# A change to a kernel

A Trainium2 kernel in raw Bass. Each change is traced through the code before it is run; then its result is given, and at the end why.

## The inputs

From the reference program:

~~~python
kernel_name = 'mk_gnn_resnorm_d2_gnn_r8_6a9ec3'
~~~

The reference program's inputs, by name, type and shape:

~~~text
x: float32 [6250, 128]
src: int32 [100000]
dst: int32 [100000]
edge_attr_2: float32 [100000, 2]
edge_attr_8: float32 [100000, 8]
L0_gnn_Wq: float32 [128, 128]
L0_gnn_bq: float32 [128]
L0_gnn_Wk: float32 [128, 128]
L0_gnn_bk: float32 [128]
L0_gnn_Wv: float32 [128, 128]
L0_gnn_bv: float32 [128]
L0_gnn_Wo: float32 [128, 128]
L0_gnn_bo: float32 [128]
L1_gnn_eW1: float32 [258, 128]
L1_gnn_eb1: float32 [128]
L1_gnn_eW2: float32 [128, 128]
L1_gnn_eb2: float32 [128]
L1_gnn_nW1: float32 [256, 128]
L1_gnn_nb1: float32 [128]
L1_gnn_nW2: float32 [128, 128]
L1_gnn_nb2: float32 [128]
~~~

## The kernel

This version passes the check below. Parts that the changes do not touch are left out, as marked.

~~~python
from contextlib import ExitStack
import concourse.bass as bass
from concourse import mybir
ALU = mybir.AluOpType
ACT = mybir.ActivationFunctionType
AX_X = mybir.AxisListType.X
F32 = mybir.dt.float32
BF16 = mybir.dt.bfloat16
I32 = mybir.dt.int32
P = 128
N = 6250
E = 100000
# ... lines 13 to 15 left out
NW = -(-N // P)
NP = NW * P
LAST = N - (NW - 1) * P
ET = 784
LASTE = E - (P - 1) * ET
G = 4
NT = -(-(E // P + NW) // (2 * G)) * 2 * G
SLOTS = NT * P
PAIRS = NT // (2 * G)
R = 16
C_ATTR, C_DST, C_SL, C_ID = 8, 10, 11, 12
WC = NW + 1
NOSLOT = float(1 << 27)
CHUNKS = P // H
CT = NT // CHUNKS
LINE = CT * P
ACC = 4
AROWS = NP + P
ZC = 10
BIG = float(2 ** 100)
EPS = 1e-5
MARK = 1.1
# ... lines 38 to 43 stand in the diff
    return [stack.enter_context(nc.semaphore(n)) for n in names.split()]
class Epoch(ExitStack):
    def __init__(self):
        super().__init__()
# ... lines 48 to 52 left out
def wait_count(eng, sem, count):
    if not isinstance(count, int) or count > 0:
        eng.wait_ge(sem, count)
def constants(c):
    nc, k = c.nc, c.stack
    sb = lambda n, s, d: k.enter_context(nc.sbuf_tensor(n, s, d))
# ... lines 59 to 64 left out
    c.win = {"src": sb("win_src", [1, NT], I32)}
# ... lines 66 to 70 left out
    (s_set, s_lane) = semaphores(nc, c.sems, "const_set lane_number")
    with ExitStack() as t:
        ii = t.enter_context(nc.sbuf_tensor("iota_int", [P, P], I32))
        li = t.enter_context(nc.sbuf_tensor("lane_int", [P, 1], I32))
# ... lines 75 to 108 left out
def load_edges(c, a, e):
    nc = c.nc
    s_def, s_ids, s_win, s_lane = semaphores(nc, c.sems, "defaults_set ids_in window_of lane_of")
    c.s_rfill, c.s_azero = semaphores(nc, c.stack, "records_filled sums_zeroed")
    s_zero, s_rcopy = semaphores(nc, c.sems, "fill_zeroed record_parts")
    e.s_in, e.s_tail = semaphores(nc, c.stack, "edges_in tails_set")
    tail = slice(P - 32, P)
    with nc.Block() as block:
        @block.gpsimd
        def _(pool):
            pool.memset(e.ids["src"][tail, LASTE:ET], NW * P).then_inc(s_def, 1)
            pool.memset(e.ids["dst"][tail, LASTE:ET], 0).then_inc(s_def, 1)
            pool.memset(e.attr[tail, LASTE * 2:ET * 2], 0.0).then_inc(e.s_tail, 1)
# ... lines 122 to 165 left out
def each_pair(eng, step, lead=0, lag=0):
    for i in range(-lead, 2):
        for b in range(2):
            step(i, b)
    with eng.Fori(2, IT // 2 - 2) as i:
        for b in range(2):
            step(i, b)
    for i in range(IT // 2 - 2, IT // 2 + lag):
        for b in range(2):
            step(i, b)
# ... lines 176 to 179 left out
def count_nodes(c, e):
    nc = c.nc
    s_win, s_lane, s_mm, s_step, s_turn, s_past, s_row, s_cnt, s_pre = semaphores(
        nc, c.sems, "count_windows count_lanes counted base_step ends_turned tile_past tile_windows "
        "node_counts nodes_before")
    s_z, s_f, s_io, s_rec = semaphores(nc, c.sems, "zero_set float_masks tile_iota record_attrs")
    with ExitStack() as t:
        sb = lambda n, s, d: t.enter_context(nc.sbuf_tensor(n, s, d))
# ... lines 188 to 207 left out
        with nc.Block() as block:
# ... lines 209 to 214 left out
            def _(pool):
                pool.memset(zero[:, :], 0.0).then_inc(s_z, 1)
                pool.memset(endc[:, :], 1e9).then_inc(s_z, 1)
# ... lines 218 to 220 left out
                pool.memset(e.start[:, NW:WC], NOSLOT).then_inc(s_z, 1)
            @block.scalar
            def _(act):
                act.activation(onef[:, :], c.ones[:, :], ACT.Copy).then_inc(s_f, 1)
                act.activation(trif[:, :], c.tri[:, :], ACT.Copy).then_inc(s_f, 1)
                act.wait_ge(e.s_in, 64)
                act.activation(e.rec[:, :, 0:H], e.mask[:, :].rearrange("p (t h) -> p t h", h=H), ACT.Copy).then_inc(s_rec, 1)
                act.activation(e.rec[:, :, C_ATTR:C_ATTR + 2], e.attr[:, :].rearrange("p (t h) -> p t h", h=2),
                               ACT.Copy).then_inc(s_rec, 1)
            @block.vector
            def _(dve):
# ... lines 232 to 242 left out
                dve.wait_ge(s_mm, IT + 1)
                dve.tensor_copy(hist[:, :], ps_c[:, 0:NW]).then_inc(s_cnt, 1)
                dve.wait_ge(s_pre, 1)
                step(dve.tensor_scalar(cnti[:, :], ps_n[:, 0:NW], float(P - 1), None, ALU.add))
# ... lines 247 to 250 left out
                step(dve.tensor_scalar(base[:, :], til[:, :], float(P), None, ALU.mult))
                dve.tensor_tensor(e.start[:, 0:NW], ps_n[:, 256:256 + NW], base[:, :], ALU.add)
                dve.wait_ge(s_turn, 1)
                dve.wait_ge(s_z, 3)
# ... lines 255 to 257 left out
                for j in range(2):
                    dve.wait_ge(s_row, j + 1)
                    dve.tensor_scalar(c.win["src"][0:1, j * HT:(j + 1) * HT], ps_w[j][0:1, 0:HT], float(NW - 1), None,
                                      ALU.min)
            @block.tensor
            def _(pe):
                pe.wait_ge(s_z, 1)
                pe.wait_ge(s_f, 2)
# ... lines 266 to 274 left out
                each_pair(pe, count)
# ... lines 276 to 280 left out
                pe.transpose(ps_e[0:NW, 0:P], ends[:, :], c.ident[:, :]).then_inc(s_turn, 1)
                for j in range(2):
                    pe.wait_ge(s_past, 1)
                    pe.matmul(ps_w[j][:, 0:HT], c.ones[:, :], past[:, j * HT:(j + 1) * HT],
                              start=True, stop=True).then_inc(s_row, 1)
# ... lines 286 to 294 stand in the diff
        nc, c.sems, "x_in k_out w_in qkv_bias place_parts qkv_ready qv_read k_read")
    with ExitStack() as t:
        sb = lambda n, s, d: t.enter_context(nc.sbuf_tensor(n, s, d))
        ohl = sb("place_oh", [P, 2, P, PG], BF16)
        ohw = sb("place_ohw", [P, 2, PG, WC], BF16)
# ... lines 300 to 304 left out
        slot = sb("slot", [P, PG], F32)
        sloti = sb("sloti", [P, PG], I32)
        tile = sb("slot_tile_16", [P, PG], I32)
        mul = sb("slot_mul", [P, PG], I32)
# ... lines 309 to 316 stand in the diff
        bk = sb("b_qkv_rows", [P, 3 * F], BF16)
        xt = sb("xt", [P, P], F32)
        kt = sb("k_rows", [P, F], F32)
        pst = t.enter_context(nc.psum_tensor("ps_place_t", [P, PG * P], BF16))
# ... lines 321 to 325 left out
        with nc.Block() as block:
            @block.sync
            def _(sp):
                for j, (m, v) in enumerate((("WqT", "bq"), ("WkT", "bk"), ("WvT", "bv"))):
                    sp.dma_start(w[:, j * F:(j + 1) * F], a[m]).then_inc(s_w, 16)
                    sp.dma_start(bias[:, j * F:(j + 1) * F], row_vector(a[v], F)).then_inc(s_w, 16)
                def load(win, cols=P):
                    wait_count(sp, s_mm, win)
                    sp.dma_start(xt[:, 0:cols], a["xT"][:, bass.ds(win * P, cols)]).then_inc(s_x, 16)
                def store(win):
                    sp.wait_ge(s_k, win + 1)
                    sp.dma_start(c.k_dram[bass.ds(win * P, P), :], kt[:, :]).then_inc(s_kout, 16)
# ... lines 338 to 351 left out
            def _(dve):
# ... lines 353 to 383 left out
                def finish(i, b):
# ... lines 385 to 388 left out
                    ahead, half, there = pair_at(i, b, 2)
                    if there:
                        windows(ahead, half)
                    dve.tensor_reduce(slot[:, :], own[:, :, :], AX_X, ALU.add).then_inc(s_red, 1)
                    dve.wait_ge(s_red, g + 1)
                    dve.tensor_copy(sloti[:, :], slot[:, :]).then_inc(s_int, 1)
# ... lines 395 to 399 left out
                    dve.scalar_tensor_tensor(out=lane[:, :], in0=tile[:, :], scalar=-float(P // CHUNKS), in1=slot[:, :],
                                             op0=ALU.mult, op1=ALU.add).then_inc(s_lane, 1)
                    dve.wait_ge(s_mul, g + 1)
                    dve.tensor_scalar(chunk[:, :], mul[:, :], 20, None, ALU.arith_shift_right).then_inc(s_chunk, 1)
                    dve.wait_ge(s_lane, g + 1)
                    dve.scalar_tensor_tensor(out=line[:, :], in0=lane[:, :], scalar=float(NT), in1=tile[:, :],
# ... lines 406 to 413 stand in the diff
                        at, half, there = pair_at(i, b, by)
                        if there:
                            work(at, half)
                    if isinstance(i, int) and i == -1:
# ... lines 418 to 420 left out
                def bias_rows_of_qkv():
                    dve.wait_ge(s_w, 96)
# ... lines 423 to 437 left out
                each_pair(dve, step, lead=1)
            @block.scalar
            def _(act):
                def turned(i, b):
                    g = 2 * i + b
                    act.wait_ge(s_tr, g + 1)
                    wait_count(act, s_slots, g - 1)
                    act.activation(lt[:, b].rearrange("p k n -> p (k n)"), pst[:, :], ACT.Copy).then_inc(s_lt, 1)
                def window(win):
                    act.wait_ge(s_mm, win + 1)
                    cols = bass.ds(win * F, F)
# ... lines 449 to 451 left out
                    act.activation(kt[:, :], psx[:, F:2 * F], ACT.Copy).then_inc(s_k, 1)
                def step(i, b):
                    if b == 0 and (not isinstance(i, int) or 0 <= i < NW):
                        window(i)
                    later, half, there = pair_at(i, b, 2)
# ... lines 457 to 460 left out
            def _(pe):
                def project(win):
                    pe.wait_ge(s_w, 96)
# ... lines 464 to 466 left out
                    wait_count(pe, s_k, win)
                    pe.matmul(psx[:, 0:3 * F], c.ones[:, :], bk[:, :], start=True, stop=False)
                    pe.matmul(psx[:, 0:3 * F], xt[:, :], w[:, :], start=False, stop=True).then_inc(s_mm, 1)
                def turn(i, b):
# ... lines 471 to 475 left out
                    ins.then_inc(s_tr, 1)
# ... lines 477 to 503 left out
                def step(i, b):
                    here = pair_at(i, b, 0)[2]
                    ahead, half, any_ahead = pair_at(i, b, 1)
                    later, later_half, any_later = pair_at(i, b, 2)
                    if any_ahead:
                        count(ahead, half)
                        gram(ahead, half)
# ... lines 511 to 513 left out
                        project(i)
                    if any_later:
                        turn(later, later_half)
                each_pair(pe, step, lead=1)
# ... lines 518 to 540 stand in the diff
LB = -(-NT // P)
RING = 4
def each_group(eng, step, lead=0, lag=0, groups=NG, rings=1):
    for g in range(-lead, rings * RING):
        step(g, g % RING)
    with eng.Fori(rings, groups // RING - 1) as i:
        for r in range(RING):
            step(RING * i + r, r)
    for g in range(groups - RING, groups + lag):
        step(g, g % RING)
def group_at(g, r, by, groups=NG):
    there = not isinstance(g, int) or 0 <= g + by < groups
    return g + by, (r + by) % RING, there
def ring_count(g, r, each):
    return (g - r + RING) * (each // RING)
def load_windows(eng, c, regs, side, g, n=1):
    eng.reg_load(regs[:n * G], c.win[side][0:1, bass.ds(g * G, n * G)])
    return [eng.snap(r, min_val=0, max_val=NW - 1) for r in regs[:n * G]]
def lane_onehot(dve, c, t0, n, out):
    return dve.tensor_tensor(out, c.iotab[:, :, 0:n], c.lane[:, bass.ds(t0, n)].unsqueeze(1).to_broadcast([P, P, n]),
                             ALU.is_equal)
# ... lines 562 to 568 stand in the diff
        with nc.Block() as block:
            @block.sync
            def _(sp):
                for j in range(LB):
                    t0, n = j * P, min(P, NT - j * P)
                    sp.dma_start(c.rec[:, t0:t0 + n, :].rearrange("p t r -> p (t r)"),
                                 c.rec_dram[:, t0 * R:(t0 + n) * R]).then_inc(s_r[j], 16)
                for j in range(LB):
                    t0, n = j * P, min(P, NT - j * P)
                    sp.wait_ge(s_row, j + 1)
                    sp.dma_start(c.lanes_dram[t0:t0 + n, :], rows[0:n, j, :]).then_inc(s_out, 16)
                sp.wait_ge(s_out, 16 * LB)
            @block.vector
            def _(dve):
                for j in range(LB):
# ... lines 584 to 589 stand in the diff
                    t0, n = j * P, min(P, NT - j * P)
                    pe.wait_ge(s_l, j + 1)
                    wait_count(pe, s_row, j - 1)
                    pe.transpose(ps[j % 2][0:n, 0:P], c.lane[:, t0:t0 + n], c.identb[:, :]).then_inc(s_t, 1)
            @block.scalar
            def _(act):
                for j in range(LB):
                    n = min(P, NT - j * P)
                    act.wait_ge(s_t, j + 1)
                    act.activation(rows[0:n, j, :], ps[j % 2][0:n, 0:P], ACT.Copy).then_inc(s_row, 1)
def lanes_of(c, t0, n):
    flat = c.lanes_dram.rearrange("t n -> (t n)")
# ... lines 602 to 610 stand in the diff
    s_turn, s_init = semaphores(nc, c.sems, "sc_gather_turn sc_init")
    s_fid, s_new, s_pen, s_own, s_trail, s_lead = semaphores(
        nc, c.sems, "sc_first_id sc_new_node sc_penalty sc_first_only sc_trailing sc_leading")
    SG = 2 * G
    GH = SG * H
    NS = NT // SG
    with ExitStack() as t:
# ... lines 618 to 624 stand in the diff
        block_sc = sb("sc_block", [P, 2, P], F32)
        block_id = sb("sc_block_ids", [P, 2, P], F32)
        new = sb("sc_new", [P, P], F32)
        own = sb("sc_own", [P, P], F32)
# ... lines 629 to 631 left out
        with nc.Block() as block:
            @block.sync
            def _(sp):
                def lanes(g, r):
                    wait_count(sp, s_oht, g - 1)
                    sp.dma_start(lane_rows[:, r % 2, :], lanes_of(c, g * SG, SG)).then_inc(s_lr[r % 2], 16)
                each_group(sp, lanes, rings=2, groups=NS)
            @block.gpsimd
            def _(pool):
# ... lines 641 to 664 stand in the diff
                def one_hots(g, r):
                    dve.wait_ge(s_lr[r % 2], (g - r) * 8 + 16 * (r // 2 + 1))
                    wait_count(dve, s_q, g - 1)
                    dve.tensor_scalar(oht[:, r % 2].rearrange("p k n -> p (k n)"), lane_rows[:, r % 2, :], c.pid[:, 0:1],
                                      None, ALU.is_equal).then_inc(s_oht, 1)
                def ids(g, r):
                    if r % 2 == 0:
                        wait_count(dve, s_idt, g - 2)
                        dve.tensor_copy(block_id[:, r // 2].rearrange("p (c h) -> p c h", h=H),
                                        c.rec[:, bass.ds(g * SG, CHUNKS), C_ID].unsqueeze(2).to_broadcast([P, CHUNKS, H])
                                        ).then_inc(s_ids, 2)
                flat = dot[:, :, :].rearrange("p k h -> p (k h)")
                def product(g, r):
                    dve.wait_ge(s_q, g + 1)
                    dve.wait_ge(s_k[r], ring_count(g, r, 16 * SG))
                    dve.tensor_tensor(prod[:, :], psq[r % 2][:, :], kg[:, r, :], ALU.mult).then_inc(s_prod, 1)
                def dots(g, r):
                    dve.wait_ge(s_prod, g + 1)
                    dve.tensor_reduce(flat, prod[:, :].rearrange("p (j d) -> p j d", d=D), AX_X,
                                      ALU.add).then_inc(s_dot, 1)
                def add_mask(g, r):
                    dve.wait_ge(s_dot, g + 1)
                    if r % 2 == 0:
                        wait_count(dve, s_line, g - 2)
                    dve.tensor_tensor(block_sc[:, r // 2, r % 2 * GH:(r % 2 + 1) * GH].rearrange("p (k h) -> p k h", h=H),
                                      dot[:, :, :], c.rec[:, bass.ds(g * SG, SG), 0:H], ALU.add).then_inc(s_sc, 1)
                def breaks(g, r):
                    if r % 2 == 0:
                        return
                    dve.wait_ge(s_idk, g + 1)
# ... lines 695 to 697 left out
                    cols = bass.ds((g - 1) * GH, P)
# ... lines 699 to 705 left out
                    dve.wait_ge(s_kept, g + 1)
# ... lines 707 to 713 left out
                    dve.tensor_reduce(c.lead[:, bass.ds(g - 1, 1)], own[:, :], AX_X, ALU.max).then_inc(s_lead, 2)
                def step(g, r):
                    for by, work in ((0, product), (2, one_hots), (0, dots), (0, ids), (-2, breaks),
                                     (0, add_mask)):
                        at, slot, there = group_at(g, r, by, NS)
# ... lines 719 to 722 left out
            def _(act):
                def lines(g, r):
                    if r % 2 == 0:
                        return
                    act.wait_ge(s_line, g + 1)
                    act.activation(c.sc[:, bass.ds((g - 1) * GH, P)], psl[:, 0:P], ACT.Copy).then_inc(s_kept, 2)
                    act.wait_ge(s_idt, g + 1)
                    wait_count(act, s_steps, g - 1)
                    if not (isinstance(g, int) and g == 1):
                        act.activation(c.idt[:, 0:1], c.idt[:, P:P + 1], ACT.Copy).then_inc(s_shift, 2)
                        act.wait_ge(s_shift, g - 1)
                    act.activation(c.idt[:, 1:P + 1], psi[:, 0:P], ACT.Copy).then_inc(s_idk, 2)
                each_group(act, lines, rings=2, groups=NS)
            @block.tensor
            def _(pe):
                def queries(g, r):
                    b = r % 2
                    win = load_windows(pe, c, c.pe_regs, "src", 2 * g, 2)
                    pe.wait_ge(s_oht, g + 1)
                    wait_count(pe, s_prod, g - 1)
# ... lines 743 to 755 left out
                def step(g, r):
                    for by, work in ((1, queries), (-1, lines)):
                        at, slot, there = group_at(g, r, by, NS)
# ... lines 759 to 761 left out
def softmax(c):
    nc = c.nc
    names = ("sm_step sm_masks sm_cols sm_shifted sm_heads sm_spread sm_less sm_exp sm_sum")
    (s_step, s_mask, s_col, s_shift, s_head, s_spread, s_less, s_exp, s_sum) = semaphores(
        nc, c.sems, names)
    QUARTERS = 4
    QL = LINE // QUARTERS
    with ExitStack() as t:
        sb = lambda n, s, d: t.enter_context(nc.sbuf_tensor(n, s, d))
# ... lines 771 to 783 left out
        lead = sb("sm_lead", [P, 1], F32)
# ... lines 785 to 790 left out
        with nc.Block() as block:
            @block.vector
            def _(dve):
# ... lines 794 to 844 left out
                back, after = top[:, ::-1], pen[:, 1:LINE + 1][:, ::-1]
# ... lines 846 to 885 left out
def weigh(c):
# ... lines 887 to 889 left out
    (s_oh, s_tr, s_oht, s_v, s_dst, s_away, s_row, s_same, s_con, s_mrg, s_first, s_pick, s_idx, s_out) = semaphores(
        nc, c.sems, names)
    s_sent = semaphores(nc, c.stack, "we_sent0 we_sent1 we_sent2 we_sent3")
    s_turn, s_added, s_pad = semaphores(nc, c.sems, "we_scatter_turn we_sum_free we_padded")
    s_inv, s_weight, s_first_turned, s_kept = semaphores(
# ... lines 895 to 898 left out
    with ExitStack() as t:
        sb = lambda n, s, d: t.enter_context(nc.sbuf_tensor(n, s, d))
# ... lines 901 to 908 left out
        idx = sb("we_idx", [P, RING, G], I32)
# ... lines 910 to 917 left out
        with nc.Block() as block:
# ... lines 919 to 933 left out
            def _(dve):
# ... lines 935 to 945 left out
                def front(g, r):
                    wait_count(dve, s_tr, g - 1)
                    rec = c.rec[:, bass.ds(g * G, G), :]
# ... lines 949 to 978 left out
                def index(g, r):
                    b = r % 2
                    dve.wait_ge(s_pick, g + 1)
                    for k in range(G):
                        wait_count(dve, s_sent[k], 16 * (g - RING + 1))
                    dve.tensor_scalar(idx[:, r, :], pick[:, b, :], c.trash[:, 0:1], None, ALU.add).then_inc(s_idx, 1)
                def step(g, r):
                    for by, work in ((-2, test), (-1, alike), (-2, choose), (2, front), (-2, index), (-1, weighed),
                                     (3, divide), (4, inverse)):
                        at, slot, there = group_at(g, r, by)
# ... lines 989 to 994 left out
            def _(act):
# ... lines 996 to 1010 left out
                def step(g, r):
                    for by, work in ((0, turned), (-2, leave)):
                        at, slot, there = group_at(g, r, by)
# ... lines 1014 to 1019 left out
            def _(pe):
# ... lines 1021 to 1060 left out
                def step(g, r):
                    for by, work in ((1, turn), (0, values), (-1, merge), (0, rows_of)):
                        at, slot, there = group_at(g, r, by)
# ... lines 1064 to 1069 left out
def each_batch(eng, step, lead=0, lag=0):
# ... lines 1071 to 1083 left out
    for by, work in works:
# ... lines 1085 to 1093 left out
def middle(c, a):
# ... lines 1095 to 1098 left out
     s_ab, s_b, s_part, s_rest) = semaphores(nc, c.sems, names)
# ... lines 1100 to 1107 left out
    with ExitStack() as t:
        sb = lambda n, s, d: t.enter_context(nc.sbuf_tensor(n, s, d))
# ... lines 1110 to 1145 left out
        with nc.Block() as block:
# ... lines 1147 to 1187 left out
            def _(dve):
# ... lines 1189 to 1248 left out
                def attribute(i):
                    def work(g, b, m):
# ... lines 1251 to 1299 left out
            def _(act):
# ... lines 1301 to 1311 left out
                def destination_half(g, b, m):
                    wait_count(act, s_bo[b], 16 * (g // 2))
                    act.activation(bt[:, b, 0:m, :].rearrange("p w f -> p (w f)"), psb[b][:, 0:m * F],
                                   ACT.Copy).then_inc(s_b, 1)
                def later_part(j):
                    def work(g, b, m):
# ... lines 1318 to 1320 left out
                def sums_in(g, b, m):
                    act.wait_ge(s_tr, g + 1)
                    wait_count(act, s_o, g - 1)
# ... lines 1324 to 1331 left out
            def _(pe):
                def turn(g, b, m):
                    pe.wait_ge(s_sum, 3 * g + 3)
# ... lines 1335 to 1337 left out
                    ins.then_inc(s_tr, 1)
                def project(g, b, m):
                    if g == 0:
                        pe.wait_ge(s_w, 48)
# ... lines 1342 to 1349 left out
                    ins.then_inc(s_o, 1)
# ... lines 1351 to 1356 left out
                def halves(g, b, m):
                    pe.wait_ge(s_x1t, g + 1)
                    wait_count(pe, s_rest, 2 * (g - 2) + 1)
                    wait_count(pe, s_b, g - 1)
                    for k in range(m):
                        x = c.x1t[:, (g * BW + k) * P:(g * BW + k + 1) * P]
                        pe.matmul(psa[b][:, k * F:(k + 1) * F], x, w1[:, 0:F], start=True, stop=True)
                        ins = pe.matmul(psb[b][:, k * F:(k + 1) * F], x, w1[:, F:2 * F], start=True, stop=True)
                    ins.then_inc(s_ab, 1)
                for step in range(-2, BATCHES + 1):
# ... lines 1367 to 1375 stand in the diff
    s_turn, s_ones = semaphores(nc, c.sems, "ed_gather_turn ed_ones_set")
    K = 9 * 2 * G
    GP = G * P
    with ExitStack() as t:
        sb = lambda n, s, d: t.enter_context(nc.sbuf_tensor(n, s, d))
        parts, wc = c.attr_parts, c.attr_weights
        w2 = sb("w_2", [P, F], F32)
        b2 = sb("b_2", [P, F], F32)
# ... lines 1384 to 1393 stand in the diff
        ef = sb("ed_efs", [P, 2, G, F], F32)
        pst = t.enter_context(nc.psum_tensor("ps_ed_oht", [P, 1024], BF16))
        psz = [t.enter_context(nc.psum_tensor(f"ps_z{b}", [P, 512], F32)) for b in range(2)]
        pso = [t.enter_context(nc.psum_tensor(f"ps_ed_o{b}", [P, 512], F32)) for b in range(2)]
        pss = [t.enter_context(nc.psum_tensor(f"ps_ed_s{b}", [P, 512], F32)) for b in range(2)]
        with nc.Block() as block:
            @block.sync
            def _(sp):
                sp.dma_start(w2[:, :], a["eW2"]).then_inc(s_w, 16)
                sp.dma_start(b2[:, :], row_vector(a["eb2"], F)).then_inc(s_w, 16)
                def lanes(g, r):
                    if r % 2 == 0:
                        wait_count(sp, s_oht, g - 2)
                        sp.dma_start(lane_rows[:, r // 2, :], lanes_of(c, g * G, 2 * G)).then_inc(s_lr[r // 2], 16)
                each_group(sp, lanes, rings=2)
            @block.gpsimd
            def _(pool):
# ... lines 1411 to 1430 stand in the diff
                    dve.tensor_scalar(oht[:, r].rearrange("p k n -> p (k n)"),
                                      lane_rows[:, r // 2, r % 2 * GP:(r % 2 + 1) * GP], c.pid[:, 0:1], None,
                                      ALU.is_equal).then_inc(s_oht, 1)
                    wait_count(dve, s_tr, g - RING + 1)
                    dve.tensor_copy(attr[:, r, 0:K].rearrange("p (j x) -> p j x", j=3),
                                    parts[:, bass.ds(g * 6 * G, 6 * G)].unsqueeze(1).to_broadcast([P, 3, 6 * G])
                                    ).then_inc(s_at, 1)
                def by_edges(g, r):
                    wait_count(dve, s_sum, g - RING + 1)
                    dve.tensor_tensor(ohf[:, r], c.iota[:, :].unsqueeze(1).to_broadcast([P, G, P]),
                                      c.lane[:, bass.ds(g * G, G)].unsqueeze(2).to_broadcast([P, G, P]),
                                      ALU.is_equal).then_inc(s_ohf, 1)
                def back(g, r):
                    win = load_windows(dve, c, c.dve_regs, "src", g)
                    dve.wait_ge(s_sum, g + 1)
                    for k in range(G):
                        dve.wait_ge(s_add, G * g + k + 1)
# ... lines 1448 to 1454 stand in the diff
                dve.memset(c.vals[:, :], 0.0).then_inc(s_add, 1)
                dve.wait_ge(s_pad, 1)
                dve.wait_ge(s_w, 32)
# ... lines 1458 to 1466 left out
                dve.tensor_scalar(b2k[:, :], b2p[:, 0, :], c.ident[:, 0:1], None, ALU.mult).then_inc(s_bias, 1)
                for j in (1, 2):
                    n += 1
# ... lines 1470 to 1476 stand in the diff
                    act.wait_ge(s_tr, g + 1)
                    wait_count(act, s_z, g - 1)
                    act.activation(att[:, r % 2, :], pst[:, 0:P], ACT.Copy).then_inc(s_att, 1)
                def hidden(g, r):
                    act.wait_ge(s_z, g + 1)
                    wait_count(act, s_o, g - 1)
                    act.activation(ht[:, r % 2, :], psz[r % 2][:, :], ACT.Silu).then_inc(s_h, 1)
                def feature(g, r):
                    act.wait_ge(s_o, g + 1)
                    wait_count(act, s_sum, g - 1)
                    act.activation(ef[:, r % 2].rearrange("p k f -> p (k f)"), pso[r % 2][:, :],
                                   ACT.Silu).then_inc(s_f, 1)
                def step(g, r):
                    for by, work in ((1, turned), (0, hidden), (-1, feature)):
                        at, slot, there = group_at(g, r, by)
                        if there:
                            work(at, slot)
                each_group(act, step, lead=1, lag=1, rings=2)
            @block.tensor
            def _(pe):
                pe.wait_ge(s_w, 32)
                pe.wait_ge(s_bias, 8)
                def turn(g, r):
                    pe.wait_ge(s_at, g + 1)
                    wait_count(pe, s_att, g)
                    pe.transpose(pst[:, 0:P], attr[:, r, :], c.identb[:, :]).then_inc(s_tr, 1)
                def inputs(g, r):
                    b = r % 2
                    win = load_windows(pe, c, c.pe_regs, "src", g)
                    pe.wait_ge(s_att, g + 1)
                    pe.wait_ge(s_oht, g + 1)
                    wait_count(pe, s_h, g - 1)
                    for k in range(G):
                        z = psz[b][:, k * P:(k + 1) * P]
                        pe.matmul(z, wc[:, k, :], att[:, b, :], start=True, stop=False)
                        for j in range(3):
                            pe.matmul(z, c.tab[:, j, bass.ds(win[k] * F, F)], oht[:, r, k, :], start=False, stop=False)
                        if k == 0:
                            pe.wait_ge(s_b[r], ring_count(g, r, 16 * G))
                        ins = pe.matmul(z, bg[:, r, k * F:(k + 1) * F], c.ident[:, :], start=False, stop=True,
                                        is_transpose=True)
                    ins.then_inc(s_z, 1)
                def second(g, r):
                    b = r % 2
                    pe.wait_ge(s_h, g + 1)
                    wait_count(pe, s_f, g - 1)
# ... lines 1523 to 1527 left out
                    ins.then_inc(s_o, 1)
                def sums(g, r):
                    b = r % 2
                    pe.wait_ge(s_f, g + 1)
                    pe.wait_ge(s_ohf, g + 1)
# ... lines 1533 to 1536 left out
                    ins.then_inc(s_sum, 1)
                def step(g, r):
                    for by, work in ((1, turn), (0, inputs), (-2, sums), (-1, second)):
                        at, slot, there = group_at(g, r, by)
# ... lines 1541 to 1543 left out
def finale(c, a, out):
# ... lines 1545 to 1547 left out
    (s_w, s_b, s_bias, s_set, s_pre, s_hid, s_o, s_res, s_tot, s_mean, s_cen, s_sq, s_var, s_std, s_rstd, s_norm,
     s_out) = semaphores(nc, c.sems, names)
    s_x = semaphores(nc, c.sems, "fi_x_in0 fi_x_in1 fi_x_in2 fi_x_in3")
    HALF = BATCHES // 2 + 1
    with ExitStack() as t:
        sb = lambda n, s, d: t.enter_context(nc.sbuf_tensor(n, s, d))
# ... lines 1554 to 1576 left out
        with nc.Block() as block:
# ... lines 1578 to 1650 left out
            def _(dve):
# ... lines 1652 to 1668 left out
                def residual(g):
                    n, m = size(g) * F, size(g)
                    dve.wait_ge(s_x[g % 4], 16 * (g // 4 + 1))
                    dve.wait_ge(s_o, g + 1)
                    dve.tensor_tensor(c.work[:, nodes(g)], pso[g % 4][:, 0:n], xr[:, g % 4, 0:n], ALU.add).then_inc(s_res, 1)
# ... lines 1674 to 1706 left out
def clear_semaphores(c, sems):
    nc = c.nc
    with nc.Block() as block:
        @block.gpsimd
        def _(pool):
            for s in sems:
                pool.sem_clear(s)
def program(nc, a, out):
    with ExitStack() as stack:
        c = Ctx()
        c.nc, c.stack = nc, stack
# ... lines 1718 to 1721 left out
        c.rec_dram = dram("records_dram", [P, NT * R])
        c.lanes_dram = nc.dram_tensor("lanes_dram", [NT, P], BF16, kind="Internal").ap()
        c.rec_rows = c.rec_dram.rearrange("p (t r) -> (p t) r", r=R)
        c.acc_dram = [dram(f"sums_dram{n}", [AROWS, F]) for n in range(ACC)]
        c.pe_regs = [nc.tensor.alloc_register(f"pe_window{k}") for k in range(2 * G)]
        c.dve_regs = [nc.vector.alloc_register(f"dve_window{k}") for k in range(2 * G)]
        sb = lambda st, n, s, d: st.enter_context(nc.sbuf_tensor(n, s, d))
        with Epoch() as c.sems:
            constants(c)
# ... lines 1731 to 1736 stand in the diff
                with ExitStack() as st:
                    e = Ctx()
                    e.ids = {s: sb(st, "ids_" + s, [P, ET], I32) for s in SIDES}
                    e.hi = sb(st, "win_of", [P, ET], BF16)
                    e.lane = sb(st, "lane_of", [P, ET], BF16)
                    e.start = sb(st, "starts", [P, WC], F32)
                    e.rec = c.rec[:, 0:ET, :]
                    c.rfill = sb(st, "rfill", [P, RF, R], F32)
                    c.fill = sb(st, "zero_rows", [P, ZC * F], F32)
                    with ExitStack() as st2:
                        e.tmpi = sb(st2, "tmp_int", [P, ET], I32)
                        e.attr = sb(st2, "attr_in", [P, ET * 2], F32)
                        e.mask = sb(st2, "mask_in", [P, ET * H], F32)
# ... lines 1750 to 1752 left out
                with ExitStack() as st:
                    c.sc = sb(st, "scores", [P, LINE], F32)
                    with ExitStack() as st2:
# ... lines 1756 to 1759 left out
                        c.lead = sb(st2, "leading_maxima", [P, NT // (2 * G)], F32)
# ... lines 1761 to 1764 left out
            clear_semaphores(c, c.sems.taken)
        with ExitStack() as c.sems:
            c.x1t = sb(stack, "x1t", [P, NP], F32)
            c.work = sb(stack, "work", [P, NP], F32)
            c.attr_parts = c.work[:, 0:NT * 3].bitcast(BF16)
            c.attr_weights = sb(stack, "attr_weights", [P, G, F], BF16)
            middle(c, a)
            c.vals = sb(stack, "vals", [P, NP], F32)
# ... lines 1773 to 1792 left out
~~~

## The check

Each version is built for the chip and then run in the instruction-level simulator with its race detector on. The run must end, and the outputs must be finite and agree with the reference within bounds. A version can fail by a data race, a semaphore race, a deadlock, NaN or inf, wrong values, a read of memory that it has not written, or a refusal by the build. The simulator fills memory that was never written with NaN and refuses most reads of bytes that still belong to an earlier tile. The race detector takes semaphore waits and drains, with what follows from them, as order. Queue order serves between TensorE's matmuls and transposes, except in the row-tile case below; on another engine it does not order a compute instruction's write after an earlier compute instruction's read, whatever the distance. It also counts as data races, when nothing orders them, two engines on one PSUM bank and 32-partition quadrant, reads included; two matmuls from different row tiles of one tiling mode into one bank and quadrant; and two Pool instructions in which different Q7 cores both read or both write the same 16 partitions, the cores being counted from each operand's start partition. A wait on an engine's compute instruction covers its earlier compute instructions. Most reads of SBUF or PSUM bytes last written under another tensor's name are refused, padding included.

## Change 1, to the kernel above

~~~diff
--- before.py
+++ after.py
@@ -38,6 +38,7 @@
 PG = 8
 IT = ET // PG
 RF = NT // 16
+AHEAD = 6
 class Ctx:
     pass
 def semaphores(nc, stack, names):
@@ -286,9 +287,9 @@
 def place_and_project(c, e, a):
     nc = c.nc
     names = ("place_onehot_n place_onehot_w place_turned place_onehot_t place_gram place_earlier place_table_kept "
-             "place_counted place_slots masked slot slot_int slot_tile slot_scaled slot_lane slot_chunk slot_line row_index rec_slot")
+             "place_counted place_slots masked slot slot_int slot_tile slot_scaled slot_lane slot_chunk slot_line row_index")
     (s_ohl, s_ohw, s_tr, s_lt, s_gram, s_gm, s_tab, s_hist, s_slots, s_msk, s_red, s_int, s_tile, s_mul, s_lane, s_chunk,
-     s_line, s_idx, s_rec) = semaphores(nc, c.sems, names)
+     s_line, s_idx) = semaphores(nc, c.sems, names)
     s_sent = semaphores(nc, c.stack, "records_sent0 records_sent1")
     (s_turn,) = semaphores(nc, c.sems, "scatter_turn")
     (s_x, s_kout, s_w, s_bias, s_parts, s_mm, s_qv, s_k) = semaphores(
@@ -309,8 +310,7 @@
         chunk = sb("slot_chunk_i", [P, PG], I32)
         lane = sb("slot_lane_f", [P, PG], F32)
         line = sb("slot_line_f", [P, PG], F32)
-        idx = sb("row_idx", [P, 2, PG], I32)
-        out = sb("rec_out", [P, 2, PG, R], F32)
+        idx = sb("row_idx", [P, ET], I32)
         w = sb("w_qkv", [P, 3 * F], F32)
         bias = sb("b_qkv", [P, 3 * F], F32)
         bp = sb("b_qkv_parts", [P, 3, 3 * F], BF16)
@@ -406,8 +406,7 @@
                                              op0=ALU.mult, op1=ALU.add).then_inc(s_line, 1)
                     dve.wait_ge(s_chunk, g + 1)
                     dve.wait_ge(s_line, g + 1)
-                    wait_count(dve, s_sent[b], 16 * PG * i)
-                    dve.scalar_tensor_tensor(out=idx[:, b, :], in0=chunk[:, :], scalar=-float(NT - 1), in1=line[:, :],
+                    dve.scalar_tensor_tensor(out=idx[:, bass.ds(g * PG, PG)], in0=chunk[:, :], scalar=-float(NT - 1), in1=line[:, :],
                                              op0=ALU.mult, op1=ALU.add).then_inc(s_idx, 1)
                 def step(i, b):
                     for by, work in ((2, nodes), (1, keep), (1, earlier), (0, finish)):
@@ -518,23 +517,14 @@
             @block.gpsimd
             def _(pool):
                 pool.wait_ge(c.s_rfill, 16 * (NT // RF))
-                def record(g, b, j):
-                    pool.tensor_copy(out[:, b, j, :], e.rec[:, bass.ds(g * PG + j, 1), :].rearrange("p t r -> p (t r)")
-                                     ).then_inc(s_rec, 1)
-                def send(i, b):
-                    g = 2 * i + b
-                    wait_count(pool, s_sent[b], 16 * PG * i)
-                    record(g, b, 0)
+                for g in range(IT):
                     pool.wait_ge(s_idx, g + 1)
-                    for j in range(PG):
-                        if j + 1 < PG:
-                            record(g, b, j + 1)
-                        pool.wait_ge(s_rec, PG * g + j + 1)
-                        pool.sem_inc(s_turn, 1)
+                    wait_count(pool, s_sent[g % 2], 16 * PG * (g // 2 - AHEAD // 2))
+                    pool.sem_inc(s_turn, 1)
+                    for t in range(g * PG, (g + 1) * PG):
                         pool.indirect_dma_start(
-                            c.rec_rows, bass.IndirectOffsetOnAxis(ap=idx[:, b, j:j + 1], axis=0),
-                            out[:, b, j, :], None, bounds_check=SLOTS - 1, oob_is_err=False).then_inc(s_sent[b], 16)
-                each_pair(pool, send)
+                            c.rec_rows, bass.IndirectOffsetOnAxis(ap=idx[:, t:t + 1], axis=0),
+                            e.rec[:, t, :], None, bounds_check=SLOTS - 1, oob_is_err=False).then_inc(s_sent[g % 2], 16)
                 for b in range(2):
                     pool.wait_ge(s_sent[b], 16 * PG * (IT // 2))
 NG = NT // G
@@ -562,7 +552,7 @@
 def load_records(c):
     nc = c.nc
     s_r = semaphores(nc, c.sems, " ".join(f"records_in{j}" for j in range(LB)))
-    s_l, s_t, s_row, s_out = semaphores(nc, c.sems, "lanes_taken lanes_turned lane_rows lanes_out")
+    s_l, s_t, s_row, s_out, s_di = semaphores(nc, c.sems, "lanes_taken lanes_turned lane_rows lanes_out dst_index")
     with ExitStack() as t:
         rows = t.enter_context(nc.sbuf_tensor("lane_rows", [P, LB, P], BF16))
         ps = [t.enter_context(nc.psum_tensor(f"ps_lanes{b}", [P, 1024], BF16)) for b in range(2)]
@@ -584,6 +574,7 @@
                     t0, n = j * P, min(P, NT - j * P)
                     dve.wait_ge(s_r[j], 16)
                     dve.tensor_copy(c.lane[:, t0:t0 + n], c.rec[:, t0:t0 + n, C_SL]).then_inc(s_l, 1)
+                    dve.tensor_copy(c.didx[:, t0:t0 + n], c.rec[:, t0:t0 + n, C_DST]).then_inc(s_di, 1)
             @block.tensor
             def _(pe):
                 for j in range(LB):
@@ -602,9 +593,9 @@
     return row_vector(flat[bass.ds(t0 * P, n * P)], n * P)
 def score(c):
     nc = c.nc
-    names = ("sc_onehot_t sc_q sc_index sc_prod sc_dot sc_score sc_line sc_kept sc_ids sc_ids_t "
+    names = ("sc_onehot_t sc_q sc_prod sc_dot sc_score sc_line sc_kept sc_ids sc_ids_t "
              "sc_ids_kept sc_ids_shift sc_steps")
-    (s_oht, s_q, s_idx, s_prod, s_dot, s_sc, s_line, s_kept, s_ids, s_idt, s_idk, s_shift,
+    (s_oht, s_q, s_prod, s_dot, s_sc, s_line, s_kept, s_ids, s_idt, s_idk, s_shift,
      s_steps) = semaphores(nc, c.sems, names)
     s_lr = semaphores(nc, c.sems, "sc_lanes_in0 sc_lanes_in1")
     s_k = semaphores(nc, c.stack, "sc_k_in0 sc_k_in1 sc_k_in2 sc_k_in3")
@@ -618,7 +609,6 @@
         sb = lambda n, s, d: t.enter_context(nc.sbuf_tensor(n, s, d))
         lane_rows = sb("sc_lane_rows", [P, 2, SG * P], BF16)
         oht = sb("sc_oht", [P, 2, SG, P], F32)
-        idx = sb("sc_idx", [P, RING, SG, R], I32)
         kg = sb("sc_k", [P, RING, SG * F], F32)
         prod = sb("sc_prods", [P, SG * F], F32)
         dot = sb("sc_dots", [P, SG, H], F32)
@@ -641,24 +631,15 @@
                 pool.memset(c.idt[:, 0:1], -5.0).then_inc(s_init, 1)
                 pool.memset(c.lead[:, :], -BIG).then_inc(s_init, 1)
                 pool.memset(c.trail[:, :, :], -BIG).then_inc(s_init, 1)
-                def index(g, r, k):
-                    if k == 0:
-                        wait_count(pool, s_k[r], (g - r) * (16 * SG // RING))
-                    pool.tensor_copy(idx[:, r, k, :], c.rec[:, bass.ds(g * SG + k, 1), :].rearrange("p t r -> p (t r)")
-                                     ).then_inc(s_idx, 1)
-                def gather(g, r):
+                for g in range(NS):
+                    r = g % RING
                     wait_count(pool, s_prod, g - RING + 1)
+                    pool.sem_inc(s_turn, 1)
                     for k in range(SG):
-                        ahead, slot, there = (g, r, True) if k + 1 < SG else group_at(g, r, 1, NS)
-                        if there:
-                            index(ahead, slot, (k + 1) % SG)
-                        pool.wait_ge(s_idx, SG * g + k + 1)
-                        pool.sem_inc(s_turn, 1)
+                        t = g * SG + k
                         pool.indirect_dma_start(kg[:, r, k * F:(k + 1) * F], None, c.k_dram[:, :],
-                                                bass.IndirectOffsetOnAxis(ap=idx[:, r, k, C_DST:C_DST + 1], axis=0)
+                                                bass.IndirectOffsetOnAxis(ap=c.didx[:, t:t + 1], axis=0)
                                                 ).then_inc(s_k[r], 16)
-                index(0, 0, 0)
-                each_group(pool, gather, groups=NS)
             @block.vector
             def _(dve):
                 dve.wait_ge(s_init, 3)
@@ -1367,9 +1348,9 @@
                     works(step, (1, project), (-1, halves), (2, turn), (0, turn_rows))
 def edges(c, a):
     nc = c.nc
-    names = ("ed_weights ed_padded ed_onehot_f ed_turned ed_attr_t ed_onehot_t ed_index ed_attr ed_z ed_h "
+    names = ("ed_weights ed_padded ed_onehot_f ed_turned ed_attr_t ed_onehot_t ed_attr ed_z ed_h "
              "ed_o ed_f ed_sums ed_added ed_bias")
-    (s_w, s_pad, s_ohf, s_tr, s_att, s_oht, s_idx, s_at, s_z, s_h, s_o, s_f, s_sum,
+    (s_w, s_pad, s_ohf, s_tr, s_att, s_oht, s_at, s_z, s_h, s_o, s_f, s_sum,
      s_add, s_bias) = semaphores(nc, c.sems, names)
     s_lr = semaphores(nc, c.sems, "ed_lanes_in0 ed_lanes_in1")
     s_b = semaphores(nc, c.stack, "ed_b_in0 ed_b_in1 ed_b_in2 ed_b_in3")
@@ -1384,10 +1365,9 @@
         b2p = sb("b_2_parts", [P, 3, F], BF16)
         b2k = sb("b_2_rows", [P, F], BF16)
         lane_rows = sb("ed_lane_rows", [P, 2, 2 * GP], BF16)
-        ohf = sb("ed_ohf", [P, RING, G, P], F32)
+        ohf = c.rec[:, 0:RING * G * P // R, :].rearrange("p t r -> p (t r)").rearrange("p (b k n) -> p b k n", b=RING, k=G)
         oht = sb("ed_oht", [P, RING, G, P], BF16)
         att = sb("ed_attr_t", [P, 2, P], BF16)
-        idx = sb("ed_idx", [P, RING, G], I32)
         bg = sb("ed_bg", [P, RING, G * F], F32)
         attr = sb("ed_attrs", [P, RING, P], BF16)
         ht = sb("ed_hts", [P, 2, GP], F32)
@@ -1411,20 +1391,17 @@
                 pool.memset(attr[:, :, :], 0.0).then_inc(s_ones, 1)
                 pool.wait_ge(s_ones, 1)
                 pool.memset(attr[:, :, K:K + 3], 1.0).then_inc(s_pad, 1)
-                def gather(g, r):
-                    pool.wait_ge(s_idx, g + 1)
+                for g in range(NG):
+                    r = g % RING
                     wait_count(pool, s_z, g - RING + 1)
                     pool.sem_inc(s_turn, 1)
                     for k in range(G):
+                        t = g * G + k
                         pool.indirect_dma_start(bg[:, r, k * F:(k + 1) * F], None, c.b_dram[:, :],
-                                                bass.IndirectOffsetOnAxis(ap=idx[:, r, k:k + 1], axis=0)
+                                                bass.IndirectOffsetOnAxis(ap=c.didx[:, t:t + 1], axis=0)
                                                 ).then_inc(s_b[r], 16)
-                each_group(pool, gather)
             @block.vector
             def _(dve):
-                def index(g, r):
-                    wait_count(dve, s_b[r], (g - r) * (16 * G // RING))
-                    dve.tensor_copy(idx[:, r, :], c.rec[:, bass.ds(g * G, G), C_DST]).then_inc(s_idx, 1)
                 def front(g, r):
                     dve.wait_ge(s_lr[r // 2], ring_count(g, r, 16))
                     wait_count(dve, s_z, g - RING + 1)
@@ -1448,7 +1425,7 @@
                         acc = c.vals[:, bass.ds(win[k] * P, P)]
                         dve.tensor_tensor(acc, acc, pss[r % 2][:, k * P:(k + 1) * P], ALU.add).then_inc(s_add, 1)
                 def step(g, r):
-                    for by, work in ((3, index), (2, front), (0, by_edges), (-3, back)):
+                    for by, work in ((2, front), (0, by_edges), (-3, back)):
                         at, slot, there = group_at(g, r, by)
                         if there:
                             work(at, slot)
@@ -1470,7 +1447,7 @@
                     dve.wait_ge(s_bias, n)
                     dve.scalar_tensor_tensor(out=b2k[:, :], in0=b2p[:, j, :], scalar=c.ident[:, j:j + 1],
                                              in1=b2k[:, :], op0=ALU.mult, op1=ALU.add).then_inc(s_bias, 1)
-                each_group(dve, step, lead=3, lag=3, rings=2)
+                each_group(dve, step, lead=2, lag=3, rings=2)
             @block.scalar
             def _(act):
                 def turned(g, r):
@@ -1731,6 +1708,7 @@
             c.tab = sb(stack, "tab", [P, 3, NP], BF16)
             c.qtab = c.tab[:, :, :].rearrange("p j n -> p (j n)")[:, 0:2 * NP].bitcast(F32)
             c.lane = sb(stack, "lanes", [P, NT], BF16)
+            c.didx = sb(stack, "dst_index", [P, NT], I32)
             c.rec = sb(stack, "records", [P, NT, R], F32)
             with ExitStack() as values:
                 c.vtab = sb(values, "value_tab", [P, NP], F32)
~~~

### Trace

1. Hunks in order.
 - `AHEAD = 6` is added.
 - place: semaphore `rec_slot` is dropped; `idx` grows from [P,2,PG] to [P,ET] I32; `out` goes.
 - place, DVE: the `s_sent[b]` wait before writing `idx` goes; the output becomes `idx[:, bass.ds(g * PG, PG)]`.
 - place, Pool: the copy-and-send loop becomes an unrolled loop. Each DMA reads `e.rec[:, t, :]`, with the wait `s_sent[g % 2]` ≥ `16 * PG * (g // 2 - AHEAD // 2)`.
 - load_records: DVE writes the new `c.didx` and increments `s_di`.
 - score: `sc_idx` and `sc_index` go; gathers take `c.didx[:, t:t + 1]`.
 - edges: `ed_idx`, `s_idx` and DVE's `index` go; `ohf` becomes a view of `c.rec`; DVE's lead is 2.
 - program: `c.didx` [P,NT] I32 is allocated.

2. Constants. ET = 784, PG = 8, so IT = 98. NW = 49 and E // P = 781; ceil(830/8) = 104, so NT = 832. SG = 8 gives NS = 104; NG = 208. NP = 6272.

3. place, index buffer. Is an `idx` column rewritten while a DMA still reads it? Group g writes columns 8g to 8g+7: g=0 takes 0-7, g=49 takes 392-399, g=97 takes 776-783. Each column is written once, so the removed DVE wait guarded a reuse that no longer exists. The read of column t follows `pool.wait_ge(s_idx, g + 1)`, and `.then_inc(s_idx, 1)` sits on the write. Closed.

4. place, source. The DMA now reads 16 contiguous F32 words per partition of `e.rec`, where Pool's copy read the same words before. The mask and attribute columns come from ACT in `count_nodes`; the writers of other columns are in omitted lines. The old copy of group g's first record was issued after the previous group's index waits, so for g=0 it preceded any `s_idx` wait. The new read is after `s_idx` ≥ g+1 and is thus no earlier in Pool's order. Later overwriting of `c.rec` by `load_records` follows the final `pool.wait_ge(s_sent[b], 16 * PG * (IT // 2))` = 6272 on each of two semaphores: 49 groups × 8 DMAs × 16. That is the full total, so every source read and DRAM write is finished. The data closes here.

5. place, throttle. What exactly satisfies the new wait on `s_sent[g % 2]`? By hand for parity 0:
 - g=0, 2, 4, 6: the target is 128·(0-3) to 128·(3-3), at most 0. `wait_count` emits nothing. Four groups are issued, 32 DMAs, with 512 increments pending.
 - g=8: the target is 128·(4-3) = 128, while increments up to 512 are outstanding or done.
 - g=50: the target is 128·22 = 2816; already issued is 128·25 = 3200.
 - g=96: the target is 128·45 = 5760; already issued is 128·48 = 6144.
 
 So from g=8 on the wait stands 384 below the count issued.

6. Does anything order those increments, so that the first 128 must be group 0's? Between g=0 and g=8, Pool waits only on `s_idx`, which DVE raises without reading `s_sent` any more (the diff removes `wait_count(dve, s_sent[b], 16 * PG * i)`). No wait stands between groups 0, 2, 4 and 6 on this semaphore. Waits on the other parity start at g=9 and cover a different semaphore.

 On completion, the Trainium skill's DMA page says that two DMAs through the same engine are not ordered, and that when two in flight share one semaphore, a wait for the earlier one's count can pass through the later one's early engine completions. SWDGE posts +1 from each of 16 engines, so group 2's DMAs may supply part of the 128 while a DMA of group 0 is unfinished. Being on one Pool queue does not supply the order.

7. Is this met by the old loop too? The old Pool waited for 16·8·i before group 2i+b: at i=1 for 128 with exactly 128 issued, at i=4 for 512 with exactly 512 issued. Each wait demanded the whole issued total, so only one set of increments could meet it. The new wait is a partial count. Other semaphores show the contrast. `load_records` has a separate `s_r[j]` for each load issued back to back on one queue, and score splits `s_lr` in two because two lane loads can be in flight. The new throttle drops that discipline.

8. Does the partial count also damage data? The wait protects no buffer: `idx` and `e.rec` are not reused, destination rows of different DMAs are intended to be distinct, and final completion is taken in full. Wrong values do not follow. What remains is the semaphore fault itself: a wait that different increments can meet.

9. place, Pool's bookkeeping. `s_rec` loses its increments and its waits together. `s_turn` falls from 8 to 1 increment per group; no printed line waits on it. Closed as far as printed lines reach.

10. `c.didx`, writer and legality. DVE copies `c.rec[:, t0:t0 + n, C_DST]`, F32 to I32 in SBUF, after `dve.wait_ge(s_r[j], 16)`. Seven blocks cover 0-127 up to 768-831 (n=64), so all 832 columns are written. Destination ids below 6272 are exact in fp32. `s_di` has no printed waiter. Is the later Pool read unordered? The writes are in the previous `nc.Block()`; `count_nodes` likewise writes `c.win["src"]` with no increment on the printed lines, and `load_windows` reads it in later blocks. So the block's end must carry that order; the same boundary separates `didx` from score.

11. score gathers. t = g·8+k runs 0-7, then 416-423 at g=52, then 824-831 at g=103, all inside 832. Slot reuse: g=4 waits `s_prod` ≥ 1, g=52 waits 49, g=103 waits 100, each being the product of group g-4. Does `s_k[r]` have step 5's flaw? The consumer of g waits 128·(g//4+1); gather g+4 needs `s_prod` ≥ g+1, which DVE raises only after that wait. The count is the whole issued total, so this one closes.

12. edges gathers. t = 4g+k ends at 831. The `bg` slot is freed by `s_z` ≥ g-3. PE waits 64·(g//4+1) on `s_b[r]` before the instruction that raises `s_z` to g+1, so gather g+4 cannot add early. The removed `s_idx` wait and its producer go together. `lead=2` starts front(0) at step -2; by_edges starts at 0.

13. edges, `ohf`. 4·4·128/16 = 128 slots of `c.rec`, 2048 F32 words, so the shape fits under the tensor name `records`. The former reader of `c.rec` here, `index`, is gone; `by_edges` uses `c.lane` and `c.iota`, and attributes come from `c.work`. Reuse at g=4 waits `s_sum` ≥ 1. Earlier readers lie in previous blocks. Closed.

14. Space. Place grows by 3136 - 64 - 1024 = 2048 bytes per partition, plus 3328 for `didx`, 5376 in all. Score grows by 1280 and edges shrinks. The omitted allocations prevent forming the total, so this supports no finding.

15. Forecast. The fault reached first is Pool's wait at g=8: 128 demanded on `s_sent[0]` with 512 in play and no order among the contributors. It recurs at every later group and exists whatever the timing, so a semaphore race is expected. The remaining doubt is whether the detector takes one Pool queue's completions as ordered. The `didx` and `ohf` changes appear sound.

Verdict before the run: it fails with a semaphore race (chance of passing: 25 in 100).

### Result

The version failed with a semaphore race.

~~~text
SemaphoreRace: Pool (I-1825) waits for semaphore $143 records_sent0 >= 128, which can be met by Pool (I-1619) (incremented it to 16), Pool (I-1622) (incremented it to 32), Pool (I-1625) (incremented it to 48), Pool (I-1628) (incremented it to 64), Pool (I-1631) (incremented it to 80), Pool (I-1634) (incremented it to 96), Pool (I-1637) (incremented it to 112), Pool (I-1640) (incremented it to 128) and also by Pool (I-1775) (incremented it to 400), Pool (I-1778) (incremented it to 416), Pool (I-1781) (incremented it to 432), Pool (I-1784) (incremented it to 448), Pool (I-1787) (incremented it to 464), Pool (I-1790) (incremented it to 480), Pool (I-1793) (incremented it to 496), Pool (I-1796) (incremented it to 512): on hardware the wait may pass after either.
~~~

## Trying a fix

Steps 5 and 6 found this fault: records_sent0 >= 128 is the wait at g=8, meant for group 0's eight DMAs; the increments to 400 through 512 belong to group 6. A repair can make each wait a full total while six groups stay in flight, with AHEAD semaphores.

~~~diff
--- before.py
+++ after.py
@@ -291,5 +291,5 @@
     (s_ohl, s_ohw, s_tr, s_lt, s_gram, s_gm, s_tab, s_hist, s_slots, s_msk, s_red, s_int, s_tile, s_mul, s_lane, s_chunk,
      s_line, s_idx) = semaphores(nc, c.sems, names)
-    s_sent = semaphores(nc, c.stack, "records_sent0 records_sent1")
+    s_sent = semaphores(nc, c.stack, " ".join(f"records_sent{j}" for j in range(AHEAD)))
     (s_turn,) = semaphores(nc, c.sems, "scatter_turn")
     (s_x, s_kout, s_w, s_bias, s_parts, s_mm, s_qv, s_k) = semaphores(
@@ -520,12 +520,12 @@
                 for g in range(IT):
                     pool.wait_ge(s_idx, g + 1)
-                    wait_count(pool, s_sent[g % 2], 16 * PG * (g // 2 - AHEAD // 2))
+                    wait_count(pool, s_sent[g % AHEAD], 16 * PG * (g // AHEAD))
                     pool.sem_inc(s_turn, 1)
                     for t in range(g * PG, (g + 1) * PG):
                         pool.indirect_dma_start(
                             c.rec_rows, bass.IndirectOffsetOnAxis(ap=idx[:, t:t + 1], axis=0),
-                            e.rec[:, t, :], None, bounds_check=SLOTS - 1, oob_is_err=False).then_inc(s_sent[g % 2], 16)
-                for b in range(2):
-                    pool.wait_ge(s_sent[b], 16 * PG * (IT // 2))
+                            e.rec[:, t, :], None, bounds_check=SLOTS - 1, oob_is_err=False).then_inc(s_sent[g % AHEAD], 16)
+                for b in range(AHEAD):
+                    pool.wait_ge(s_sent[b], 16 * PG * (-(-(IT - b) // AHEAD)))
 NG = NT // G
 LB = -(-NT // P)
~~~

Before group g, each semaphore has been raised only by groups g-6, g-12 and so on, so its wait demands everything issued on it and later increments follow that wait. The final totals are 17 groups for b=0 and 1 and 16 for the rest, 98 in all. Four more semaphores outlive this stage; their full budget is not printed. A fault in the later `didx` or `ohf` parts could still show, but their traced orders look sound. Chance of passing: 82 in 100.

The patched version passed the check.

The run confirms that the six full-total waits satisfy the race detector; the patched version was not run on a chip. The patch cures the fault. It gives up some run-ahead: up to six groups may be in flight, where the failing version's counts allowed eight. "each semaphore has been raised only by groups g-6, g-12 and so on" holds only for `s_sent[g % AHEAD]`, the one that group g waits on.

## Why change 1 failed

The message shows a wait that different increments can meet. Such a wait is a race, unless the uncounted increments are ordered after the wait or after those it counted. Before the change, `wait_count(pool, s_sent[b], 16 * PG * i)` gave that order by demanding everything issued on its semaphore.

On a chip the early pass is real, but likely harmless to data (not run): `idx` columns are written once, and the full final waits cover `e.rec` and the records. Any effect on descriptor-ring occupancy is not settled.

The trace in hindsight. The forecast was right, and steps 5 and 6 decided it. The result settles step 15's doubt for this wait: one Pool queue's increments of `records_sent0` do not count as ordered among themselves. Step 10 inferred the order at a block's end, and steps 3, 9 and 13 rest partly on left-out lines. The patched version keeps the `didx` and `ohf` changes, so no fault in them stops the check. Step 14 could form no space total; the patched version was built and run, so the space suffices.

To carry over. When a change lets more DMAs run ahead on a shared completion semaphore, compare each wait's target with everything already issued on it: a target below that total can be met by later DMAs, even if the wait guards no buffer, unless something orders their increments after the ones that the wait counts.
